# Attention phase of the macaron kernel: spreading the weight loads over the tail of the first expert loop, per-head semaphores for the stacked Q/K tiles, and a later start for the first batch's V projection

A Trainium2 kernel in raw Bass, reviewed for correctness before it was run.

## The reference

~~~python
import numpy as np
import jax
import jax.numpy as jnp
def _softmax(x, axis=-1):
    return jax.nn.softmax(x, axis=axis)
def _gelu(x):
    return jax.nn.gelu(x, approximate=True)
def _silu(x):
    return jax.nn.silu(x)
def _sigmoid(x):
    return jax.nn.sigmoid(x)
def _layernorm(x, axis=-1, eps=1e-05):
    m = jnp.mean(x, axis=axis, keepdims=True)
    v = jnp.var(x, axis=axis, keepdims=True)
    return (x - m) / jnp.sqrt(v + eps)
def _scatter_add(tgt, idx, src, axis=0):
    return tgt.at[idx].add(src)
def _segment_sum(src, seg, n):
    return jax.ops.segment_sum(src, seg, n)
kernel_name = 'mk_macaron_d1_jaxref_r4_af0282'
def setup_inputs(seed: int=0):
    np.random.seed(seed)
    _w = jnp.asarray
    def _L0_attn_setup():
        import jax, jax.numpy as jnp
        import numpy as np
        NUM_HEADS = 16
        LN_EPS = 1e-05
        def _rope(x):
            S, D = (x.shape[-2], x.shape[-1])
            rot = D // 2
            inv_freq = 1.0 / 10000.0 ** (jnp.arange(0, rot, 2, dtype=jnp.float32) / rot)
            ang = jnp.arange(S, dtype=jnp.float32)[:, None] * inv_freq[None, :]
            ang = jnp.repeat(ang, 2, axis=-1)
            cos, sin = (jnp.cos(ang), jnp.sin(ang))
            xr, xp = (x[..., :rot], x[..., rot:])
            x1, x2 = (xr[..., 0::2], xr[..., 1::2])
            rot_half = jnp.stack((-x2, x1), axis=-1).reshape(xr.shape)
            xr = xr * cos + rot_half * sin
            return jnp.concatenate([xr, xp], axis=-1)
        key = jax.random.key(seed)
        k1, k2, k3 = jax.random.split(key, 3)
        B, S, D = (4, 512, 512)
        X = jax.random.normal(k1, (B, S, D), dtype=jnp.float32)
        ln_w = jnp.ones((D,), dtype=jnp.float32)
        ln_b = jnp.zeros((D,), dtype=jnp.float32)
        W_in = jax.random.normal(k2, (D, 3 * D), dtype=jnp.float32) * 0.02
        W_out = jax.random.normal(k3, (D, D), dtype=jnp.float32) * 0.02
        return {'X': X, 'ln_w': ln_w, 'ln_b': ln_b, 'W_in': W_in, 'W_out': W_out}
    _L0_attn_in = _L0_attn_setup()
    def _L0_ffn_setup():
        import jax, jax.numpy as jnp
        import numpy as np
        E, K, H, F = (64, 6, 512, 192)
        G, KG = (8, 4)
        SHARED_F = 192
        SCALE = 2.5
        T = 2 * 256
        CAP = 2 * (T * K // E)
        def _grouped_topk(logits, bias):
            scores = jax.nn.sigmoid(logits.astype(jnp.float32))
            scores_b = scores + bias[None, :]
            gs = scores_b.reshape(-1, G, E // G)
            group_scores = jnp.sum(jax.lax.top_k(gs, 2)[0], axis=-1)
            gidx = jax.lax.top_k(group_scores, KG)[1]
            rows = jnp.arange(group_scores.shape[0])[:, None]
            group_mask = jnp.zeros_like(group_scores).at[rows, gidx].set(1.0)
            score_mask = jnp.repeat(group_mask, E // G, axis=-1) > 0
            tmp = jnp.where(score_mask, scores_b, -jnp.inf)
            topk_ids = jax.lax.top_k(tmp, K)[1]
            topk_w = jnp.take_along_axis(scores, topk_ids, axis=-1)
            topk_w = topk_w / jnp.sum(topk_w, axis=-1, keepdims=True)
            return (topk_w * SCALE, topk_ids)
        def _routed_moe(x, topk_w, topk_ids, w_gate, w_up, w_down):
            Tn = x.shape[0]
            flat_e = topk_ids.reshape(-1)
            order = jnp.argsort(flat_e)
            se = flat_e[order]
            pos = jnp.arange(Tn * K) - jnp.searchsorted(se, se, side='left')
            tok = order // K
            valid = pos < CAP
            slot = jnp.where(valid, pos, CAP)
            buf = jnp.zeros((E, CAP + 1, H), x.dtype).at[se, slot].set(x[tok])[:, :CAP]
            h = jax.nn.silu(jnp.einsum('ech,ehf->ecf', buf, w_gate)) * jnp.einsum('ech,ehf->ecf', buf, w_up)
            out = jnp.einsum('ecf,efh->ech', h, w_down)
            gathered = out[se, jnp.minimum(pos, CAP - 1)] * valid.astype(x.dtype)[:, None]
            w = topk_w.reshape(-1)[order].astype(x.dtype)[:, None]
            return jax.ops.segment_sum(gathered * w, tok, num_segments=Tn)
        key = jax.random.key(seed)
        ks = jax.random.split(key, 9)
        s = 0.02
        return dict(hidden_states=jax.random.normal(ks[0], (2, 256, H), jnp.float32), gate_w=jax.random.normal(ks[1], (H, E), jnp.float32) * s, bias=jax.random.normal(ks[2], (E,), jnp.float32) * s, w_gate=jax.random.normal(ks[3], (E, H, F), jnp.float32) * s, w_up=jax.random.normal(ks[4], (E, H, F), jnp.float32) * s, w_down=jax.random.normal(ks[5], (E, F, H), jnp.float32) * s, ws_gate=jax.random.normal(ks[6], (H, SHARED_F), jnp.float32) * s, ws_up=jax.random.normal(ks[7], (H, SHARED_F), jnp.float32) * s, ws_down=jax.random.normal(ks[8], (SHARED_F, H), jnp.float32) * s)
    _L0_ffn_in = _L0_ffn_setup()
    _d = {'L0_attn_X': _L0_attn_in['X'], 'L0_attn_ln_w': _L0_attn_in['ln_w'], 'L0_attn_ln_b': _L0_attn_in['ln_b'], 'L0_attn_W_in': _L0_attn_in['W_in'], 'L0_attn_W_out': _L0_attn_in['W_out'], 'L0_ffn_gate_w': _L0_ffn_in['gate_w'], 'L0_ffn_bias': _L0_ffn_in['bias'], 'L0_ffn_w_gate': _L0_ffn_in['w_gate'], 'L0_ffn_w_up': _L0_ffn_in['w_up'], 'L0_ffn_w_down': _L0_ffn_in['w_down'], 'L0_ffn_ws_gate': _L0_ffn_in['ws_gate'], 'L0_ffn_ws_up': _L0_ffn_in['ws_up'], 'L0_ffn_ws_down': _L0_ffn_in['ws_down']}
    _x0 = _d['L0_attn_X']
    _d['L0_attn_X'] = jax.random.normal(jax.random.fold_in(jax.random.key(seed), 1), (4, 512, 512), dtype=_x0.dtype)
    del _x0
    return _d
def reference(L0_attn_X, L0_attn_ln_w, L0_attn_ln_b, L0_attn_W_in, L0_attn_W_out, L0_ffn_gate_w, L0_ffn_bias, L0_ffn_w_gate, L0_ffn_w_up, L0_ffn_w_down, L0_ffn_ws_gate, L0_ffn_ws_up, L0_ffn_ws_down):
    def _L0_attn_ref(X, ln_w, ln_b, W_in, W_out):
        import jax, jax.numpy as jnp
        import numpy as np
        NUM_HEADS = 16
        LN_EPS = 1e-05
        def _rope(x):
            S, D = (x.shape[-2], x.shape[-1])
            rot = D // 2
            inv_freq = 1.0 / 10000.0 ** (jnp.arange(0, rot, 2, dtype=jnp.float32) / rot)
            ang = jnp.arange(S, dtype=jnp.float32)[:, None] * inv_freq[None, :]
            ang = jnp.repeat(ang, 2, axis=-1)
            cos, sin = (jnp.cos(ang), jnp.sin(ang))
            xr, xp = (x[..., :rot], x[..., rot:])
            x1, x2 = (xr[..., 0::2], xr[..., 1::2])
            rot_half = jnp.stack((-x2, x1), axis=-1).reshape(xr.shape)
            xr = xr * cos + rot_half * sin
            return jnp.concatenate([xr, xp], axis=-1)
        B, S, D = X.shape
        H = NUM_HEADS
        Dh = D // H
        mu = jnp.mean(X, axis=-1, keepdims=True)
        var = jnp.mean(jnp.square(X - mu), axis=-1, keepdims=True)
        Xn = (X - mu) * jax.lax.rsqrt(var + LN_EPS) * ln_w + ln_b
        qkv = jnp.einsum('bsd,df->bsf', Xn, W_in)
        Q, K, V = jnp.split(qkv, 3, axis=-1)
        Q = Q.reshape(B, S, H, Dh).transpose(0, 2, 1, 3)
        K = K.reshape(B, S, H, Dh).transpose(0, 2, 1, 3)
        V = V.reshape(B, S, H, Dh).transpose(0, 2, 1, 3)
        Q, K = (_rope(Q), _rope(K))
        scores = jnp.einsum('bhqd,bhkd->bhqk', Q, K) / jnp.sqrt(jnp.float32(Dh))
        probs = jax.nn.softmax(scores, axis=-1)
        ctx = jnp.einsum('bhqk,bhkd->bhqd', probs, V)
        ctx = ctx.transpose(0, 2, 1, 3).reshape(B, S, D)
        out = jnp.einsum('bsd,df->bsf', ctx, W_out)
        return out + X
    def _L0_ffn_ref(hidden_states, gate_w, bias, w_gate, w_up, w_down, ws_gate, ws_up, ws_down):
        import jax, jax.numpy as jnp
        import numpy as np
        E, K, H, F = (64, 6, 512, 192)
        G, KG = (8, 4)
        SHARED_F = 192
        SCALE = 2.5
        T = 2 * 256
        CAP = 2 * (T * K // E)
        def _grouped_topk(logits, bias):
            scores = jax.nn.sigmoid(logits.astype(jnp.float32))
            scores_b = scores + bias[None, :]
            gs = scores_b.reshape(-1, G, E // G)
            group_scores = jnp.sum(jax.lax.top_k(gs, 2)[0], axis=-1)
            gidx = jax.lax.top_k(group_scores, KG)[1]
            rows = jnp.arange(group_scores.shape[0])[:, None]
            group_mask = jnp.zeros_like(group_scores).at[rows, gidx].set(1.0)
            score_mask = jnp.repeat(group_mask, E // G, axis=-1) > 0
            tmp = jnp.where(score_mask, scores_b, -jnp.inf)
            topk_ids = jax.lax.top_k(tmp, K)[1]
            topk_w = jnp.take_along_axis(scores, topk_ids, axis=-1)
            topk_w = topk_w / jnp.sum(topk_w, axis=-1, keepdims=True)
            return (topk_w * SCALE, topk_ids)
        def _routed_moe(x, topk_w, topk_ids, w_gate, w_up, w_down):
            Tn = x.shape[0]
            flat_e = topk_ids.reshape(-1)
            order = jnp.argsort(flat_e)
            se = flat_e[order]
            pos = jnp.arange(Tn * K) - jnp.searchsorted(se, se, side='left')
            tok = order // K
            valid = pos < CAP
            slot = jnp.where(valid, pos, CAP)
            buf = jnp.zeros((E, CAP + 1, H), x.dtype).at[se, slot].set(x[tok])[:, :CAP]
            h = jax.nn.silu(jnp.einsum('ech,ehf->ecf', buf, w_gate)) * jnp.einsum('ech,ehf->ecf', buf, w_up)
            out = jnp.einsum('ecf,efh->ech', h, w_down)
            gathered = out[se, jnp.minimum(pos, CAP - 1)] * valid.astype(x.dtype)[:, None]
            w = topk_w.reshape(-1)[order].astype(x.dtype)[:, None]
            return jax.ops.segment_sum(gathered * w, tok, num_segments=Tn)
        orig_shape = hidden_states.shape
        x = hidden_states.reshape(-1, H)
        router_logits = x @ gate_w
        topk_w, topk_ids = _grouped_topk(router_logits, bias)
        y = _routed_moe(x, topk_w, topk_ids, w_gate, w_up, w_down)
        shared = jax.nn.silu(x @ ws_gate) * (x @ ws_up) @ ws_down
        return (y + shared).reshape(orig_shape)
    x = L0_attn_X
    x = x + 0.5 * _L0_ffn_ref(_layernorm(x, axis=-1), L0_ffn_gate_w, L0_ffn_bias, L0_ffn_w_gate, L0_ffn_w_up, L0_ffn_w_down, L0_ffn_ws_gate, L0_ffn_ws_up, L0_ffn_ws_down)
    x = x + _L0_attn_ref(_layernorm(x, axis=-1), L0_attn_ln_w, L0_attn_ln_b, L0_attn_W_in, L0_attn_W_out)
    x = x + 0.5 * _L0_ffn_ref(_layernorm(x, axis=-1), L0_ffn_gate_w, L0_ffn_bias, L0_ffn_w_gate, L0_ffn_w_up, L0_ffn_w_down, L0_ffn_ws_gate, L0_ffn_ws_up, L0_ffn_ws_down)
    return x
_drawn_inputs = setup_inputs
def setup_inputs(seed=0):
    import zlib
    import numpy as np
    out = dict(_drawn_inputs(seed))
    spreads = {'L0_attn_ln_w': (1.0, 0.6), 'L0_attn_ln_b': (0.0, 0.79)}
    factors = {'L0_attn_W_in': 4.945,
     'L0_attn_W_out': 5.042,
     'L0_ffn_gate_w': 3.627,
     'L0_ffn_bias': 6.326,
     'L0_ffn_w_gate': 3.534,
     'L0_ffn_w_up': 3.455,
     'L0_ffn_w_down': 3.468}
    for name, (base, spread) in spreads.items():
        noise = np.random.default_rng([zlib.crc32(name.encode()), seed]).standard_normal(out[name].shape)
        drawn = base * np.exp(spread * noise) if base else spread * noise
        out[name] = jnp.asarray(drawn.astype(out[name].dtype))
    for name, factor in factors.items():
        out[name] = (out[name] * factor).astype(out[name].dtype)
    return out
~~~

## The kernel before

This version passed the check below.

~~~python
from contextlib import ExitStack
import concourse.bass as bass
import numpy as np
from concourse import mybir
F32 = mybir.dt.float32
F32R = mybir.dt.float32r
U32 = mybir.dt.uint32
ALU = mybir.AluOpType
ACT = mybir.ActivationFunctionType
AX = mybir.AxisListType.X
D = 512
T = 2048
NT = 16
B = 4
S = 512
NH = 16
DH = 32
E = 64
K = 6
F = 192
FH = 96
CAP = 96
NG = 8
KG = 4
ROW = D + E
EPS = 1e-5
BIG = 3.0e38
SM = float(1.0 / np.sqrt(np.float32(DH)))
C_ID, C_LM, C_IE, C_TK, C_N = 0, 128, 192, 256, 272
def shape_constants():
    c = np.zeros((128, C_N), np.float32)
    p = np.arange(128)
    c[:, C_ID:C_ID + 128] = np.eye(128)
    g = np.arange(NG)
    c[:, C_LM:C_LM + 64] = (g[None, :] < g[:, None]).astype(np.float32).reshape(1, 64)
    c[:, C_IE:C_IE + 64] = np.arange(E)[None, :]
    c[:, C_TK:C_TK + 16] = T - (np.arange(NT)[None, :] * 128 + p[:, None])
    rot = DH // 2
    inv = (np.float32(1.0) / np.float32(10000.0) ** (np.arange(0, rot, 2, dtype=np.float32) / np.float32(rot))).astype(np.float32)
    ang = np.repeat((np.arange(S, dtype=np.float32)[:, None] * inv[None, :]).astype(np.float32), 2, axis=-1)
    r = np.zeros((DH, 2, S), np.float32)
    r[:, 0, :] = 1.0
    r[:rot, 0, :] = np.cos(ang).T
    r[:rot, 1, :] = np.sin(ang).T * np.where(np.arange(rot) % 2 == 0, -1.0, 1.0)[:, None]
    return c, np.tile(r, (4, 1, 1)).astype(np.float32)
class Queues:
    def __init__(self, nc, ctx):
        self.items = {n: [] for n in ("pe", "act", "dve", "pool", "sp")}
        self.sem = {n: ctx.enter_context(nc.semaphore("done_" + n)) for n in self.items}
        self.count = dict.fromkeys(self.items, 0)
        self.dma_count = {}
        self.dma_last = {}
    def op(self, eng, fn, *waits):
        self.count[eng] += 1
        self.items[eng].append((fn, waits, self.sem[eng], 1))
        return ("done_" + eng, self.sem[eng], self.count[eng])
    def quiet(self, eng, fn, *waits):
        self.items[eng].append((fn, waits, None, 0))
    def dma(self, eng, name, sem, fn, *waits):
        self.dma_count[name] = self.dma_count.get(name, 0) + 16
        self.items[eng].append((fn, waits, sem, 16))
        self.dma_last[name] = (name, sem, self.dma_count[name])
        return self.dma_last[name]
    def wait(self, eng, *waits):
        self.items[eng].append((None, waits, None, 0))
    def all_done(self):
        return [("done_" + n, self.sem[n], v) for n, v in self.count.items() if v] + list(self.dma_last.values())
    def emit(self, eng, e):
        seen = {}
        for fn, waits, sem, by in self.items[eng]:
            for w in waits:
                for name, s, v in (w if isinstance(w, list) else [w]):
                    if seen.get(name, 0) < v:
                        e.wait_ge(s, v)
                        seen[name] = v
            if fn is not None:
                ins = fn(e)
                if sem is not None:
                    ins.then_inc(sem, by)
def macaron_kernel(nc, X_in, ln_w, ln_b, W_in, W_out, gate_w, bias, w_gate, w_up, w_down,
                   ws_gate, ws_up, ws_down, consts, rope, out):
    x_rows = X_in.rearrange("b s d -> (b s) d")
    o_rows = out.rearrange("b s d -> (b s) d")
    with ExitStack() as ctx:
        base = 16 * 1024 + 128
        names = {}
        def at(name, off, shape, dt=F32):
            names[name] = names.get(name, 0) + 1
            return nc.alloc_sbuf_tensor_at(f"{name}_{names[name]}", shape, dt, offset=base + off)
        def sem(name):
            return ctx.enter_context(nc.semaphore(name))
        KB = 1024
        X = at("X", 0, [128, NT, D])
        cst = at("cst", 32 * KB, [128, C_N])
        biasb = at("biasb", 34 * KB + 512, [128, E])
        lnw = at("lnw", 34 * KB + 768, [128, 4])
        lnb = at("lnb", 34 * KB + 800, [128, 4])
        gw = at("gw", 35 * KB, [128, 4, E])
        wsgu = at("wsgu", 36 * KB, [128, 4, 2, F])
        wsd = at("wsd", 42 * KB, [128, 2, D])
        A0 = 46 * KB
        ident = cst[:, C_ID:C_ID + 128]
        ps = [ctx.enter_context(nc.psum_tensor(f"ps{i}", [128, 2, 512], F32)) for i in range(4)]
        def bank(i):
            return ps[i // 2][:, i % 2, :]
        q = Queues(nc, ctx)
        op, dma = q.op, q.dma
        s_x = [sem(f"s_x{g}") for g in range(4)]
        s_c = sem("s_c")
        s_ln = sem("s_ln")
        s_fw = sem("s_fw")
        s_gw = sem("s_gw")
        s_aw = sem("s_aw")
        AW = 156 * KB
        win = at("win", AW, [128, 4, 3 * D])
        wout = at("wout", AW + 24 * KB, [128, 4, D])
        rp = at("rp", AW + 32 * KB, [128, 2, S])
        tx = [dma("sp", f"x{g}", s_x[g], lambda e, g=g: e.dma_start(
            X[:, 4 * g:4 * g + 4, :], x_rows[512 * g:512 * g + 512, :].rearrange("(i p) d -> p i d", p=128)))
            for g in range(4)]
        tc = dma("act", "c", s_c, lambda e: e.dma_start(cst[:, :], consts))
        tc = dma("act", "c", s_c, lambda e: e.dma_start(biasb[:, :], bias.partition_broadcast(128)))
        tln = dma("act", "ln", s_ln, lambda e: e.dma_start(lnw[:, :], ln_w.rearrange("(p c) -> p c", c=4)))
        tln = dma("act", "ln", s_ln, lambda e: e.dma_start(lnb[:, :], ln_b.rearrange("(p c) -> p c", c=4)))
        t_x = [tx[i // 4] for i in range(NT)]
        def rstd(src_var, ve, sq, r, t, wait):
            a = op("dve", lambda e: e.tensor_scalar(ve, src_var, EPS, None, ALU.add), wait)
            b = op("act", lambda e: e.activation(sq, ve, ACT.Sqrt), a)
            c = op("dve", lambda e: e.reciprocal(r, sq), b)
            c = op("dve", lambda e: e.tensor_tensor(t, r, r, ALU.mult), c)
            c = op("dve", lambda e: e.tensor_tensor(t, t, ve, ALU.mult), c)
            c = op("dve", lambda e: e.tensor_scalar(t, t, -0.5, 1.5, ALU.mult, ALU.add), c)
            return op("dve", lambda e: e.tensor_tensor(r, r, t, ALU.mult), c)
        def ffn(n, t_x, y):
            NR, NB = 7, 6
            ring = [(at("gu", A0 + r * 10 * KB, [128, 4, 2, F]), at("wd", A0 + r * 10 * KB + 6 * KB, [FH, 2, D]))
                    for r in range(NR)]
            A1 = A0 + 70 * KB
            xnT = at("xnT", A1, [128, 4, T])
            XN = at("XN", A1 + 32 * KB, [128, 4, D])
            buf = [at("buf", A1 + j * 2304, [CAP, ROW]) for j in range(NB)]
            o = A1 + NB * 2304
            bufT = [at("bufT", o + j * 1536, [128, 4, CAP]) for j in range(2)]
            sg = [at("sg", o + 3072 + j * 768, [FH, 2, CAP]) for j in range(2)]
            hT = [at("hT", o + 4608 + j * 768, [FH, 2, CAP]) for j in range(2)]
            osb = [at("osb", o + 6144 + j * 2048, [CAP, D]) for j in range(3)]
            A2 = A1 + 40 * KB
            R = [at(f"R{j}", A2 + 4 * KB * j, [128, NT, E]) for j in range(7)]
            keyT = at("keyT", A2 + 32 * KB, [128, T // 2])
            sgs = at("sgs", A2 + 36 * KB, [FH, 2, S])
            hTs = [at("hTs", A2 + 40 * KB, [FH, 2, S]), at("hTs", A2 + 4 * KB, [FH, 2, S])]
            A3 = A2 + 44 * KB
            BS = at("BS", A3, [128, NT, 6])
            MV = at("MV", A3 + 384, [128, NT, 2])
            VE = at("VE", A3 + 512, [128, NT])
            SQ = at("SQ", A3 + 576, [128, NT])
            RS = at("RS", A3 + 640, [128, NT])
            TM = at("TM", A3 + 704, [128, NT])
            V8 = at("V8", A3 + 768, [128, NT, 8])
            I8 = at("I8", A3 + 1280, [128, NT, 8], U32)
            i6 = at("i6", A3 + 2304, [128, NT])
            den = at("den", A3 + 2368, [128, NT])
            lst = at("lst", A3 + 2432, [128, CAP])
            cand = at("cand", A3 + 2816, [E, 2 * CAP])
            first = at("first", A3 + 3584, [E, CAP])
            tok = at("tok", A3 + 3968, [CAP, E], U32)
            tokf = at("tokf", A3 + 4224, [CAP, E])
            assert A3 + 4480 <= 207 * KB
            xn_d = nc.dram_tensor(f"xn_d{n}", [T, ROW], F32, kind="Internal").ap()
            s_ring = [sem(f"s_ring{n}_{r}") for r in range(NR)]
            s_xn = [sem(f"s_xn{n}_{r}") for r in range(4)]
            s_w = sem(f"s_w{n}")
            s_buf = [sem(f"s_buf{n}_{r}") for r in range(NB)]
            s_out = sem(f"s_out{n}")
            s_y = sem(f"s_y{n}")
            def load(x, *waits):
                gu, wd = ring[x % NR]
                nm, s = f"ring{n}_{x % NR}", s_ring[x % NR]
                dma("sp", nm, s, lambda e: e.dma_start(gu[:, :, 0, :], w_gate[x].rearrange("(p c) f -> p c f", c=4)), *waits)
                dma("sp", nm, s, lambda e: e.dma_start(gu[:, :, 1, :], w_up[x].rearrange("(p c) f -> p c f", c=4)))
                return dma("sp", nm, s, lambda e: e.dma_start(wd[:, :, :], w_down[x].rearrange("(c p) h -> p c h", c=2)))
            tgw = dma("act", "gw", s_gw, lambda e: e.dma_start(gw[:, :, :], gate_w.rearrange("(p c) n -> p c n", c=4)))
            tfw = dma("act", "fw", s_fw, lambda e: e.dma_start(wsgu[:, :, 0, :], ws_gate.rearrange("(p c) n -> p c n", c=4)))
            tfw = dma("act", "fw", s_fw, lambda e: e.dma_start(wsgu[:, :, 1, :], ws_up.rearrange("(p c) n -> p c n", c=4)))
            tfw = dma("act", "fw", s_fw, lambda e: e.dma_start(wsd[0:FH, :, :], ws_down.rearrange("(c p) n -> p c n", c=2)))
            tb, tr, tt, t_evT, t_lg, t_xnd = {}, {}, {}, {}, {}, {}
            def stats(g):
                gs = slice(4 * g, 4 * g + 4)
                for i in range(4 * g, 4 * g + 4):
                    tb[i] = op("dve", lambda e, i=i: e.bn_stats(BS[:, i, :], X[:, i, :]), t_x[i])
                for i in range(4 * g, 4 * g + 4):
                    tb[i] = op("dve", lambda e, i=i: e.bn_aggr(MV[:, i, :], BS[:, i, :]), tb[i])
                tr[g] = rstd(MV[:, gs, 1], VE[:, gs], SQ[:, gs], RS[:, gs], TM[:, gs], tb[4 * g + 3])
            def tile(i):
                w = [t_evT[i - 4], t_xnd[i - 4]] if i >= 4 else []
                tn = op("dve", lambda e: e.tensor_scalar(XN[:, i % 4, :], X[:, i, :], MV[:, i, 0:1], RS[:, i:i + 1],
                                                         ALU.subtract, ALU.mult), tr[i // 4], *w)
                t_xnd[i] = dma("sp", f"xn{n}_{i % 4}", s_xn[i % 4], lambda e: e.dma_start(
                    xn_d[128 * i:128 * i + 128, 0:D], XN[:, i % 4, :]), tn)
                w = [t_evT[i - 2]] if i >= 2 else []
                for c in range(4):
                    tt[i] = op("pe", lambda e, c=c: e.transpose(bank(i % 2)[:, 128 * c:128 * c + 128], XN[:, i % 4, c:D:4], ident),
                               tn, tc, *w)
                t_evT[i] = op("act", lambda e: e.copy(xnT[:, :, 128 * i:128 * i + 128],
                                                      bank(i % 2).rearrange("p (c t) -> p c t", c=4)), tt[i])
            def logits(i):
                for c in range(4):
                    t_lg[i] = op("pe", lambda e, c=c: e.matmul(
                        bank(2 + i // 8)[:, 64 * (i % 8):64 * (i % 8) + 64],
                        xnT[:, c, 128 * i:128 * i + 128], gw[:, c, :], start=(c == 0), stop=(c == 3)), t_evT[i], tgw)
            for g in range(3):
                stats(g)
            for g in range(4):
                if g == 1:
                    stats(3)
                for i in range(4 * g, 4 * g + 4):
                    tile(i)
                    if i:
                        logits(i - 1)
            logits(NT - 1)
            t_ring = {x: load(x, t_x) for x in range(NR)}
            t_hs, t_up, t_sh, t_dn, t_shc, w_out = {}, {}, {}, {}, {}, []
            def shared_up(gq):
                w = [t_hs[gq - 1]] if gq else []
                for j in range(4):
                    for c in range(4):
                        t_up[gq] = op("pe", lambda e, j=j, c=c: e.matmul(
                            bank(4 + j)[0:FH, :], wsgu[:, c, j // 2, FH * (j % 2):FH * (j % 2) + FH],
                            xnT[:, c, S * gq:S * gq + S], start=(c == 0), stop=(c == 3)), tfw, t_evT[4 * gq + 3], *w)
            t_si = {}
            def shared_silu(gq):
                w = [t_hs[gq - 1]] if gq else []
                t_si[gq] = op("act", lambda e: e.activation(sgs[:, :, :], ps[2][0:FH, :, :], ACT.Silu), t_up[gq], *w)
            def shared_mul(gq):
                w = [t_dn[gq - 2]] if gq >= 2 else []
                t_hs[gq] = op("dve", lambda e: e.tensor_tensor(hTs[gq % 2][:, :, :], sgs[:, :, :], ps[3][0:FH, :, :], ALU.mult), t_si[gq], *w)
            def shared_down(gq):
                for j in range(4):
                    i = 4 * gq + j
                    w = [t_shc[i - 2]] if i >= 2 else [t_evT[NT - 1]]
                    for h in range(2):
                        t_dn[gq] = op("pe", lambda e, j=j, i=i, h=h: e.matmul(
                            bank(i % 2), hTs[gq % 2][:, h, 128 * j:128 * j + 128], wsd[0:FH, h, :],
                            start=(h == 0), stop=(h == 1)), t_hs[gq], *w)
                    w = [t_sh[i - 4]] if i >= 4 else [t_xnd[NT - 4 + i]]
                    t_shc[i] = op("act", lambda e, i=i: e.activation(XN[:, i % 4, :], bank(i % 2), ACT.Copy, scale=0.5), t_dn[gq], *w)
                    t_sh[i] = op("pool", lambda e, i=i: e.tensor_tensor(X[:, i, :], X[:, i, :], XN[:, i % 4, :], ALU.add), t_shc[i])
                    w_out.append(dma("act", f"y{n}", s_y, lambda e, i=i: e.dma_start(y[128 * i:128 * i + 128, :], X[:, i, :]), t_sh[i]))
            SC, SB, P1, P2, SEL, W, P3 = [r[:, :, :] for r in R]
            flat = lambda ap: ap.rearrange("p i e -> p (i e)")
            grp = lambda ap: ap.rearrange("p i (g j) -> p (i g) j", j=8)
            bE = lambda ap: ap.unsqueeze(2).to_broadcast([128, NT, E])
            cE = lambda o: cst[:, o:o + 64].unsqueeze(1).to_broadcast([128, NT, E])
            dv = lambda fn, *w: op("dve", fn, *w)
            TT = lambda o, a, b, f: (lambda e: e.tensor_tensor(o, a, b, f))
            shared_up(0)
            t_sc = op("act", lambda e: e.activation(SC.rearrange("p (a i) e -> p a (i e)", a=2), ps[1][:, :, :], ACT.Sigmoid), t_lg[NT - 1])
            shared_silu(0)
            t = dv(TT(SB, SC, biasb[:, :].unsqueeze(1).to_broadcast([128, NT, E]), ALU.add), t_sc, tc)
            s8 = grp(SB)
            part = lambda ap, o, m, j: flat(ap)[:, o:o + m * j].rearrange("p (m j) -> p m j", j=j)
            h1, l1 = part(P1, 0, 128, 4), part(P1, 512, 128, 4)
            h2, l2, u2 = part(P2, 0, 128, 2), part(P2, 256, 128, 2), part(P2, 512, 128, 2)
            h3, l3, u3, gsum, rank, msk, neg = (flat(P3)[:, 128 * j:128 * j + 128] for j in range(7))
            dv(TT(h1, s8[:, :, 0::2], s8[:, :, 1::2], ALU.max), t)
            t = dv(TT(l1, s8[:, :, 0::2], s8[:, :, 1::2], ALU.min), t)
            dv(TT(h2, h1[:, :, 0::2], h1[:, :, 1::2], ALU.max), t)
            dv(TT(l2, h1[:, :, 0::2], h1[:, :, 1::2], ALU.min), t)
            t = dv(TT(u2, l1[:, :, 0::2], l1[:, :, 1::2], ALU.max), t)
            t = dv(TT(l2, l2, u2, ALU.max), t)
            dv(TT(h3, h2[:, :, 0], h2[:, :, 1], ALU.max), t)
            dv(TT(l3, h2[:, :, 0], h2[:, :, 1], ALU.min), t)
            t = dv(TT(u3, l2[:, :, 0], l2[:, :, 1], ALU.max), t)
            t = dv(TT(l3, l3, u3, ALU.max), t)
            t = dv(TT(gsum, h3, l3, ALU.add), t)
            G3 = gsum.rearrange("p (i g) -> p i g", g=NG)
            ga = G3.unsqueeze(2).to_broadcast([128, NT, NG, NG])
            gb = G3.unsqueeze(3).to_broadcast([128, NT, NG, NG])
            r4 = lambda ap: ap.rearrange("p i (g j) -> p i g j", j=NG)
            dv(TT(r4(P1), ga, gb, ALU.is_gt), t)
            t = dv(TT(r4(P2), ga, gb, ALU.is_equal), t)
            t = dv(TT(P2, P2, cE(C_LM), ALU.mult), t)
            t = dv(TT(P1, P1, P2, ALU.add), t)
            t = dv(lambda e: e.tensor_reduce(rank, grp(P1), AX, ALU.add), t)
            t = dv(lambda e: e.tensor_scalar(msk, rank, float(KG), None, ALU.is_lt), t)
            t = dv(lambda e: e.tensor_scalar(neg, msk, BIG, -BIG, ALU.mult, ALU.add), t)
            bg = lambda ap: ap.unsqueeze(2).to_broadcast([128, 128, 8])
            t = dv(TT(grp(P1), s8, bg(msk), ALU.mult), t)
            t = dv(TT(grp(P1), grp(P1), bg(neg), ALU.add), t)
            shared_mul(0)
            shared_up(1)
            shared_silu(1)
            for i in range(NT):
                tv = dv(lambda e, i=i: e.max(V8[:, i, :], P1[:, i, :]), t)
            for i in range(NT):
                ti = dv(lambda e, i=i: e.max_index(I8[:, i, :], V8[:, i, :], P1[:, i, :]), tv)
            t = dv(lambda e: e.tensor_copy(i6[:, :], I8[:, :, K - 1]), ti)
            dv(TT(P2, cE(C_IE), bE(i6[:, :]), ALU.is_le), t)
            t = dv(TT(SEL, P1, bE(V8[:, :, K - 1]), ALU.is_equal), t)
            t3 = dv(TT(P3, P1, bE(V8[:, :, K - 1]), ALU.is_gt), t)
            t = dv(TT(P2, P2, SEL, ALU.mult), t)
            t_sel = dv(TT(SEL, P2, P3, ALU.add), t, t3)
            t_key = dv(lambda e: e.scalar_tensor_tensor(
                out=P1, in0=SEL, scalar=float(T), in1=cst[:, C_TK:C_TK + 16].unsqueeze(2).to_broadcast([128, NT, E]),
                op0=ALU.mult, op1=ALU.add), t_sel)
            for i in range(8):
                tp = op("pe", lambda e, i=i: e.transpose(bank(2 + i // 4)[:, 128 * (i % 4):128 * (i % 4) + 128],
                                                         flat(P1)[:, 128 * i:128 * i + 128], ident), t_key, t_sc)
            shared_down(0)
            t = dv(TT(P2, SC, SEL, ALU.mult), t_sel)
            t = dv(lambda e: e.tensor_reduce(den[:, :], P2, AX, ALU.add), t)
            t = dv(lambda e: e.reciprocal(den[:, :], den[:, :]), t)
            t = dv(lambda e: e.scalar_tensor_tensor(out=W, in0=P2, scalar=1.25, in1=bE(den[:, :]), op0=ALU.mult, op1=ALU.mult), t)
            t_wd = dma("act", f"w{n}", s_w, lambda e: e.dma_start(xn_d[:, D:ROW].rearrange("(i p) e -> p i e", p=128), W), t)
            t_kT = dv(lambda e: e.tensor_copy(keyT[:, :].rearrange("p (a b) -> p a b", a=2), ps[1][:, :, :]), tp)
            shared_mul(1)
            shared_up(2)
            shared_silu(2)
            shared_down(1)
            t = t_kT
            for r in range(CAP // 8):
                t = dv(lambda e, r=r: e.max(lst[:, 8 * r:8 * r + 8], keyT[:, :]), t)
                if r < CAP // 8 - 1:
                    t = dv(lambda e, r=r: e.match_replace(keyT[:, :], lst[:, 8 * r:8 * r + 8], keyT[:, :], 0.0), t)
                if r == 6:
                    shared_mul(2)
                    shared_up(3)
                    shared_silu(3)
            dv(lambda e: e.tensor_copy(cand[:, 0:CAP], lst[0:E, :]), t)
            t = dv(lambda e: e.tensor_copy(cand[:, CAP:2 * CAP], lst[E:128, :]), t)
            for r in range(CAP // 8):
                t = dv(lambda e, r=r: e.max(first[:, 8 * r:8 * r + 8], cand[:, :]), t)
                if r < CAP // 8 - 1:
                    t = dv(lambda e, r=r: e.match_replace(cand[:, :], first[:, 8 * r:8 * r + 8], cand[:, :], 0.0), t)
            tp = op("pe", lambda e: e.transpose(bank(2)[0:CAP, 0:E], first[:, :], cst[0:E, C_ID:C_ID + E]), t, t_kT)
            t = dv(lambda e: e.tensor_scalar(tokf[:, :], bank(2)[0:CAP, 0:E], float(T), float(T), ALU.is_gt, ALU.mult), tp)
            t_tok = dv(lambda e: e.scalar_tensor_tensor(out=tok[:, :], in0=tokf[:, :], scalar=float(T), in1=bank(2)[0:CAP, 0:E],
                                                        op0=ALU.add, op1=ALU.subtract), t)
            shared_mul(3)
            t_buf, t_bT, t_gu, t_h, t_d, t_ev, t_out = {}, {}, {}, {}, {}, {}, {}
            def gather(x):
                w = [t_ev[x - NB]] if x >= NB else [t_tok, t_wd, t_up[3]] + [t_xnd[i] for i in range(NT - 4, NT)]
                t_buf[x] = dma("pool", f"buf{n}_{x % NB}", s_buf[x % NB], lambda e: e.indirect_dma_start(
                    out=buf[x % NB][:, :], out_offset=None, in_=xn_d, in_offset=bass.IndirectOffsetOnAxis(ap=tok[:, x:x + 1], axis=0),
                    bounds_check=T - 1, oob_is_err=True), *w)
            for x in range(NB):
                gather(x)
            shared_down(2)
            shared_down(3)
            for st in range(E + 2):
                x = st
                if x < E:
                    w = [t_bT[x - 2]] if x >= 2 else [t_shc[NT - 1]]
                    for c in range(4):
                        tt = op("pe", lambda e, x=x, c=c: e.transpose(bank(x % 2)[:, CAP * c:CAP * c + CAP],
                                                                      buf[x % NB][:, c:D:4], cst[0:CAP, C_ID:C_ID + CAP]), t_buf[x], *w)
                    w = [t_gu[x - 2]] if x >= 2 else []
                    t_bT[x] = op("act", lambda e, x=x: e.copy(bufT[x % 2][:, :, :], bank(x % 2)[:, 0:4 * CAP].rearrange("p (c t) -> p c t", c=4)), tt, *w)
                x = st - 1
                if 0 <= x < E:
                    gu, wd = ring[x % NR]
                    w = [t_h[x - 2]] if x >= 2 else []
                    for j in range(4):
                        for c in range(4):
                            t_gu[x] = op("pe", lambda e, x=x, gu=gu, j=j, c=c: e.matmul(
                                bank(2 + x % 2)[0:FH, CAP * j:CAP * j + CAP], gu[:, c, j // 2, FH * (j % 2):FH * (j % 2) + FH],
                                bufT[x % 2][:, c, :], start=(c == 0), stop=(c == 3)), t_bT[x], t_ring[x], *w)
                    w = [t_h[x - 2]] if x >= 2 else []
                    a = op("act", lambda e, x=x: e.activation(sg[x % 2][:, :, :].rearrange("p a b -> p (a b)"),
                                                              bank(2 + x % 2)[0:FH, 0:2 * CAP], ACT.Silu), t_gu[x], *w)
                    w = [t_d[x - 2]] if x >= 2 else []
                    t_h[x] = op("dve", lambda e, x=x: e.tensor_tensor(
                        hT[x % 2][:, :, :].rearrange("p a b -> p (a b)"), sg[x % 2][:, :, :].rearrange("p a b -> p (a b)"),
                        bank(2 + x % 2)[0:FH, 2 * CAP:4 * CAP], ALU.mult), a, *w)
                x = st - 2
                if 0 <= x < E:
                    gu, wd = ring[x % NR]
                    w = [t_ev[x - 2]] if x >= 2 else [t_hs[3]]
                    for h in range(2):
                        t_d[x] = op("pe", lambda e, x=x, wd=wd, h=h: e.matmul(bank(4 + x % 2)[0:CAP, :], hT[x % 2][:, h, :], wd[:, h, :],
                                                                            start=(h == 0), stop=(h == 1)), t_h[x], *w)
                    w = [t_out[x - 3]] if x >= 3 else []
                    t_ev[x] = op("dve", lambda e, x=x: e.tensor_scalar(osb[x % 3][:, :], bank(4 + x % 2)[0:CAP, :],
                                                                       buf[x % NB][:, D + x:D + x + 1], None, ALU.mult), t_d[x], *w)
                    if x + NB < E:
                        gather(x + NB)
                    t_out[x] = dma("pool", f"out{n}", s_out, lambda e, x=x: e.indirect_dma_start(
                        out=y, out_offset=bass.IndirectOffsetOnAxis(ap=tok[:, x:x + 1], axis=0), in_=osb[x % 3][:, :], in_offset=None,
                        bounds_check=T - 1, oob_is_err=True, compute_op=ALU.add), t_ev[x], *(w_out[-1:] if x == 0 else [t_out[x - 1]]))
                    if x + NR < E:
                        t_ring[x + NR] = load(x + NR, t_d[x])
                    elif x + NR == E and n == 0:
                        attention_weights(t_tok, t_wd)
            return t_out[E - 1]
        taw = []
        def attention_weights(*waits):
            dma("sp", "aw", s_aw, lambda e: e.dma_start(win[:, :, :], W_in.rearrange("(p c) n -> p c n", c=4)), *waits)
            dma("sp", "aw", s_aw, lambda e: e.dma_start(wout[:, :, :], W_out.rearrange("(c p) n -> p c n", c=4)))
            taw.append(dma("sp", "aw", s_aw, lambda e: e.dma_start(rp[:, :, :], rope)))
        def phase():
            done = q.all_done()
            for n in q.items:
                q.wait(n, done)
        def attention(t_x, taw):
            AT = 35 * KB
            St = [at("St", AT + 16 * KB * j, [98, 2, 4, S], F32R) for j in range(3)]
            xT = [at("xT", AT + 48 * KB + 8 * KB * j, [128, 4, S]) for j in range(2)]
            V = [at("V", AT + 64 * KB + 8 * KB * j, [128, 4, D]) for j in range(2)]
            NP = 12
            PT = [at("PT", AT + 80 * KB + 2 * KB * j, [128, S]) for j in range(NP)]
            HI = at("HI", AT + 104 * KB, [128, 2, S], F32R)
            LO = at("LO", AT + 108 * KB, [128, 2, S])
            cT = at("cT", AT + 112 * KB, [128, 4, S])
            o = AW + 36 * KB
            mh = at("mh", o, [4, 2, S], F32R)
            t2 = at("t2", o + 4 * KB, [128, 2, S])
            ZH = [at("ZH", o + 8 * KB + 2 * KB * j, [128, D]) for j in range(2)]
            RD = at("RD", o + 12 * KB, [128, S])
            o += 14 * KB
            on = at("on", o, [128, 32])
            Mx = at("Mx", o + 128, [128, 4, 4])
            BS = at("BS", o + 192, [128, 4, 6])
            MV = at("MV", o + 288, [128, 4, 2])
            VE, SQ, RS, TM, R2, OP, NM = [at("sm", o + 320 + 32 * j, [128, 4])[:, :] for j in range(7)]
            s_st = [sem(f"s_st{j}") for j in range(3)]
            s_m = [sem(f"s_m{j}") for j in range(3)]
            NU = 4 * B
            t_on = op("dve", lambda e: e.memset(on[:, :], 1.0))
            for j in range(3):
                t_st1 = op("pool", lambda e, j=j: e.memset(St[j][96:98, 1, :, :].bitcast(F32), 1.0))
            q.wait("pool", t_st1)
            free = [None, None]
            turn = [0]
            def take():
                turn[0] += 1
                j = turn[0] % 2
                return j, ([free[j]] if free[j] else [])
            t_stat, t_xT, t_V, t_hl, t_st, t_max, t_md, t_rows = {}, {}, {}, {}, {}, {}, {}, {}
            t_zh, t_xz, t_P, t_ST, t_exp, t_pv, t_nrm, t_O, t_xo, t_Vmm = {}, {}, {}, {}, {}, {}, {}, {}, {}, {}
            got = lambda d, k: [d[k]] if k in d else []
            def stats(b):
                for j in range(4):
                    t = op("dve", lambda e, j=j: e.bn_stats(BS[:, j, :], X[:, 4 * b + j, :]), t_x[4 * b + j])
                for j in range(4):
                    t = op("dve", lambda e, j=j: e.bn_aggr(MV[:, j, :], BS[:, j, :]), t, *got(t_xz, 4 * b - 1))
                t = rstd(MV[:, :, 1], VE, SQ, RS, TM, t)
                t = op("dve", lambda e: e.tensor_tensor(R2, RS, RS, ALU.mult), t)
                t = op("dve", lambda e: e.tensor_tensor(R2, R2, MV[:, :, 1], ALU.mult), t)
                op("dve", lambda e: e.tensor_scalar(OP, RS, 1.0, None, ALU.add), t)
                t3 = op("dve", lambda e: e.scalar_tensor_tensor(out=NM, in0=MV[:, :, 0], scalar=-1.0, in1=RS, op0=ALU.mult, op1=ALU.mult), t)
                u = rstd(R2, VE, SQ, R2, TM, t3)
                t_stat[b] = op("dve", lambda e: e.tensor_tensor(R2, R2, RS, ALU.mult), u)
            def center(i):
                j = i % 4
                z = ZH[i % 2]
                t_zh[i] = op("dve", lambda e: e.tensor_scalar(z[:, :], X[:, i, :], MV[:, j, 0:1], R2[:, j:j + 1], ALU.subtract, ALU.mult),
                             t_stat[i // 4], *got(t_xT, i - 2))
                t_xz[i] = op("dve", lambda e: e.tensor_scalar(X[:, i, :], X[:, i, :], OP[:, j:j + 1], NM[:, j:j + 1], ALU.mult, ALU.add), t_zh[i])
            def tile(i):
                b, j = i // 4, i % 4
                z = ZH[i % 2]
                bk, w = take()
                for c in range(4):
                    t = op("pe", lambda e, c=c: e.transpose(bank(bk)[:, 128 * c:128 * c + 128], z[:, c:D:4], ident), t_zh[i], *w)
                for c in range(4):
                    t_xT[i] = op("act", lambda e, c=c: e.activation(
                        xT[b % 2][:, c, 128 * j:128 * j + 128], bank(bk)[:, 128 * c:128 * c + 128], ACT.Identity,
                        bias=lnb[:, c:c + 1], scale=lnw[:, c:c + 1]), t, tln, *got(t_P, 4 * b - 5), *got(t_Vmm, 4 * b - 5))
                free[bk] = t_xT[i]
            held = {}
            def value(i, half):
                b, j = i // 4, i % 4
                if half == 0:
                    held["V"] = take()
                bk, w = held["V"]
                for c in (2 * half, 2 * half + 1):
                    t_Vmm[i] = op("pe", lambda e, c=c: e.matmul(bank(bk), xT[b % 2][:, c, 128 * j:128 * j + 128], win[:, c, 2 * D:3 * D],
                                                                start=(c == 0), stop=(c == 3)), t_xT[i], taw, *w)
                if half:
                    t_V[i] = op("act", lambda e: e.copy(V[b % 2][:, j, :], bank(bk)), t_Vmm[i], *got(t_pv, (4 * b - 5, 3)))
                    free[bk] = t_V[i]
            def project(u, k, half):
                b, g = u // 4, u % 4
                col = D * k + 128 * g
                if half == 0:
                    held["P"] = take()
                bk, w = held["P"]
                for c in (2 * half, 2 * half + 1):
                    t_P[u] = op("pe", lambda e, c=c: e.matmul(bank(bk), win[:, c, col:col + 128], xT[b % 2][:, c, :],
                                                              start=(c == 0), stop=(c == 3)), t_xT[4 * b + 3], taw, *w)
                if not half:
                    return
                w = got(t_st, u - 1)
                a = op("dve", lambda e: e.stream_shuffle(t2[:, k, :], bank(bk), [i ^ 1 for i in range(32)]), t_P[u], *got(t_hl, (u - 1, k)))
                a = op("pool", lambda e: e.tensor_tensor(t2[:, k, :], t2[:, k, :], rp[:, 1, :], ALU.mult), a, taw)
                free[bk] = d = op("dve", lambda e: e.tensor_tensor(LO[:, k, :], bank(bk), rp[:, 0, :], ALU.mult), t_P[u], taw, *w)
                t_hl[u, k] = op("pool", lambda e: e.tensor_tensor(LO[:, k, :], LO[:, k, :], t2[:, k, :], ALU.add), d, a)
            def split(u, k):
                h = op("act", lambda e: e.copy(HI[:, k, :], LO[:, k, :]), t_hl[u, k], *got(t_st, u - 1))
                t_hl[u] = op("dve", lambda e: e.tensor_tensor(LO[:, k, :].bitcast(F32R), LO[:, k, :], HI[:, k, :].bitcast(F32), ALU.subtract), h)
            def stack(u):
                d = St[u % 3]
                w = got(t_ST, u - 3)
                q_, k_ = slice(0, 1), slice(1, 2)
                for j in range(4):
                    for s_, src, x in ((0, HI, slice(0, 2)), (1, HI, q_), (1, LO, k_), (2, LO, q_), (2, HI, k_)):
                        v = src[32 * j:32 * j + 32, x, :]
                        v = v.bitcast(F32) if src is HI else v
                        t_st[u] = dma("sp", f"st{u % 3}", s_st[u % 3], lambda e, j=j, s_=s_, v=v, x=x: e.dma_start(
                            d[32 * s_:32 * s_ + 32, x, j, :].bitcast(F32), v), t_hl[u], *w)
            def scores(u, j):
                d, hl, qt = St[u % 3], j // 4, j % 4
                n = 16 * u + j
                bk = 4 + j % 2
                t = op("pe", lambda e: e.matmul(bank(bk), d[0:96, 0, hl, 128 * qt:128 * qt + 128], d[0:96, 1, hl, :],
                                                start=True, stop=True), t_st[u], *got(t_max, n - 2))
                t_max[n] = op("dve", lambda e: e.tensor_reduce(Mx[:, qt, hl:hl + 1], bank(bk), AX, ALU.max, negate=True), t, *got(t_rows, u - 1))
            def rows(u):
                bk, w = take()
                for qt in range(4):
                    t_rows[u] = op("pe", lambda e, qt=qt: e.transpose(bank(bk)[0:4, 128 * qt:128 * qt + 128], Mx[:, qt, :], ident),
                                   t_max[16 * u + 15], *w)
                a = op("act", lambda e: e.copy(mh[:, 0, :], bank(bk)[0:4, :]), t_rows[u], *got(t_md, u - 1))
                free[bk] = d = op("dve", lambda e: e.tensor_tensor(mh[:, 1, :], bank(bk)[0:4, :], mh[:, 0, :].bitcast(F32), ALU.subtract), a)
                for j in range(2):
                    t_md[u] = dma("sp", f"m{u % 3}", s_m[u % 3], lambda e, j=j: e.dma_start(
                        St[u % 3][96 + j:97 + j, 0, :, :].bitcast(F32), mh[:, j, :].bitcast(F32)), d, *got(t_ST, u - 3))
            def expo(u, j):
                d, hl, kt = St[u % 3], j % 4, j // 4
                n = 16 * u + j
                bk = 2 + j % 2
                t_ST[u] = op("pe", lambda e: e.matmul(bank(bk), d[0:98, 1, hl, 128 * kt:128 * kt + 128], d[0:98, 0, hl, :],
                                                      start=True, stop=True), t_st[u], t_md[u], t_st1, *got(t_exp, n - 2))
                m = n - NP
                t_exp[n] = op("act", lambda e: e.activation(PT[n % NP][:, :], bank(bk), ACT.Exp, scale=SM), t_ST[u],
                              *(got(t_pv, (m // 16, m % 16 // 4)) if m >= 0 else []))
            def weigh(u, kt, what):
                b = u // 4
                for hl in range(4):
                    n = 16 * u + 4 * kt + hl
                    h = 4 * (u % 4) + hl
                    lhs = V[b % 2][:, kt, DH * h:DH * h + DH] if what == 0 else on[:, :]
                    t_pv[u, kt] = op("pe", lambda e, hl=hl, lhs=lhs, n=n: e.matmul(
                        ps[3][32 * hl:32 * hl + 32, what, :], lhs, PT[n % NP][:, :], start=(kt == 0), stop=(kt == 3),
                        tile_position=(0, 32 * hl), skip_group_check=True),
                        t_exp[n], t_V[4 * b + kt], t_on, *got(t_nrm, u - 1))
            def norm(u, k):
                c = slice(128 * k, 128 * k + 128)
                r = op("dve", lambda e: e.reciprocal(RD[:, c], ps[3][:, 1, c]), t_pv[u, 3])
                if k == 3:
                    t_nrm[u] = op("dve", lambda e: e.tensor_tensor(cT[:, u % 4, :], ps[3][:, 0, :], RD[:, :], ALU.mult), r, *got(t_O, u // 4 - 1))
            def result(i):
                b, j = i // 4, i % 4
                bk, w = take()
                for c in range(4):
                    t_O[b] = op("pe", lambda e, c=c: e.matmul(bank(bk), cT[:, c, 128 * j:128 * j + 128], wout[:, c, :],
                                                              start=(c == 0), stop=(c == 3)), t_nrm[4 * b + 3], taw, *w)
                free[bk] = t_xo[i] = op("dve", lambda e: e.tensor_tensor(X[:, i, :], X[:, i, :], bank(bk), ALU.add), t_O[b], t_xz[i])
            stats(0)
            for i in range(4):
                center(i)
                tile(i)
                value(i, 0)
                value(i, 1)
            for u in range(-2, NU + 1):
                now, nxt, far, back = 0 <= u < NU, 0 <= u + 1 < NU, 0 <= u + 2 < NU, 0 <= u - 1 < NU
                if (u + 6) % 4 == 0 and 0 < (u + 6) // 4 < B:
                    stats((u + 6) // 4)
                new = 4 <= u + 6 < NT
                val = 4 <= u + 4 < NT
                b4 = u - 4 if u >= 4 and u % 4 == 0 else None
                ex, sc = 0, 0
                for j in range(16):
                    if now:
                        while ex < 16 and ex * 14 <= 15 * (j - 1):
                            expo(u, ex)
                            ex += 1
                    if nxt:
                        while sc < 16 and sc * 13 <= 16 * j:
                            scores(u + 1, sc)
                            sc += 1
                    if far and j in (0, 1, 4, 5):
                        project(u + 2, j // 4, j % 4)
                    if far and j in (3, 7):
                        split(u + 2, j // 7)
                    if far and j == 8:
                        stack(u + 2)
                    if back and j in (2, 3):
                        weigh(u - 1, 3, j - 2)
                    if back and j in (4, 5, 6, 7):
                        norm(u - 1, j - 4)
                    if now and j in (8, 9, 11, 12, 14, 15):
                        weigh(u, (j - 8) // 3, (j - 8) % 3)
                    if val and j in (6, 7):
                        value(u + 4, j - 6)
                    if new and j == 7:
                        center(u + 6)
                    if nxt and j == 13:
                        rows(u + 1)
                    if new and j == 10:
                        tile(u + 6)
                    if b4 is not None and j in (8, 10, 12, 14):
                        result(b4 + (j - 8) // 2)
            return [t_xo[i] for i in range(NT)]
        y_d = nc.dram_tensor("y_d", [T, D], F32, kind="Internal").ap()
        t_y = ffn(0, t_x, y_d)
        phase()
        s_y = [sem(f"s_yx{g}") for g in range(4)]
        t_x = [dma("sp", f"yx{g}", s_y[g], lambda e, g=g: e.dma_start(
            X[:, 4 * g:4 * g + 4, :], y_d[512 * g:512 * g + 512, :].rearrange("(i p) d -> p i d", p=128)), t_y) for g in range(4)]
        t_x = attention([t_x[i // 4] for i in range(NT)], taw)
        phase()
        t_y = ffn(1, t_x, o_rows)
        q.wait("pool", t_y)
        block = ctx.enter_context(nc.Block())
        block.sync(lambda e: q.emit("sp", e))
        block.scalar(lambda e: q.emit("act", e))
        block.vector(lambda e: q.emit("dve", e))
        block.gpsimd(lambda e: q.emit("pool", e))
        block.tensor(lambda e: q.emit("pe", e))
_INS = ["L0_attn_X", "L0_attn_ln_w", "L0_attn_ln_b", "L0_attn_W_in", "L0_attn_W_out", "L0_ffn_gate_w", "L0_ffn_bias",
        "L0_ffn_w_gate", "L0_ffn_w_up", "L0_ffn_w_down", "L0_ffn_ws_gate", "L0_ffn_ws_up", "L0_ffn_ws_down"]
def kernel(**inputs):
    import concourse.bacc as bacc
    from concourse.bass_utils import run_bass_kernel_spmd
    nc = bacc.Bacc("TRN2", target_bir_lowering=False, num_devices=1)
    given = {n: np.ascontiguousarray(inputs[n]) for n in _INS}
    given["consts"], given["rope"] = shape_constants()
    arrays, args = {}, []
    for n, a in given.items():
        arrays["in_" + n] = a
        args.append(nc.dram_tensor("in_" + n, a.shape, mybir.dt.from_np(a.dtype), kind="ExternalInput").ap())
    args.append(nc.dram_tensor("out_0", (B, S, D), F32, kind="ExternalOutput").ap())
    macaron_kernel(nc, *args)
    r = run_bass_kernel_spmd(nc, [arrays], core_ids=[0])
    return r.results[0]["out_0"]
~~~

## The change

The change shortens the way into the attention phase. The attention weights are fetched in six pieces, one after each of the last expert steps, instead of three large transfers issued together. Each stacked Q/K buffer gets one semaphore per head, so that the score matmuls of a head can start once that head's five copies have landed. The V projections of the first four tiles move behind the first Q/K projection, so the first unit's rotary and stacking work starts sooner.

~~~diff
--- before.py
+++ after.py
@@ -388,16 +388,23 @@
                         out=y, out_offset=bass.IndirectOffsetOnAxis(ap=tok[:, x:x + 1], axis=0), in_=osb[x % 3][:, :], in_offset=None,
                         bounds_check=T - 1, oob_is_err=True, compute_op=ALU.add), t_ev[x], *(w_out[-1:] if x == 0 else [t_out[x - 1]]))
                     if x + NR < E:
                         t_ring[x + NR] = load(x + NR, t_d[x])
-                    elif x + NR == E and n == 0:
-                        attention_weights(t_tok, t_wd)
+                    elif n == 0:
+                        attention_weights(x + NR - E, t_d[x], t_tok, t_wd)
             return t_out[E - 1]
         taw = []
-        def attention_weights(*waits):
-            dma("sp", "aw", s_aw, lambda e: e.dma_start(win[:, :, :], W_in.rearrange("(p c) n -> p c n", c=4)), *waits)
-            dma("sp", "aw", s_aw, lambda e: e.dma_start(wout[:, :, :], W_out.rearrange("(c p) n -> p c n", c=4)))
-            taw.append(dma("sp", "aw", s_aw, lambda e: e.dma_start(rp[:, :, :], rope)))
+        def attention_weights(k, *waits):
+            if k < 4:
+                parts = [(win[:, k, :], W_in.rearrange("(p c) n -> p c n", c=4)[:, k, :])]
+            elif k == 4:
+                parts = [(rp[:, :, :], rope)]
+            elif k == 5:
+                parts = [(wout[:, :, :], W_out.rearrange("(c p) n -> p c n", c=4))]
+            else:
+                parts = []
+            for d, v in parts:
+                taw[:] = [dma("sp", "aw", s_aw, lambda e: e.dma_start(d, v), *waits)]
         def phase():
             done = q.all_done()
             for n in q.items:
                 q.wait(n, done)
@@ -421,9 +428,9 @@
             Mx = at("Mx", o + 128, [128, 4, 4])
             BS = at("BS", o + 192, [128, 4, 6])
             MV = at("MV", o + 288, [128, 4, 2])
             VE, SQ, RS, TM, R2, OP, NM = [at("sm", o + 320 + 32 * j, [128, 4])[:, :] for j in range(7)]
-            s_st = [sem(f"s_st{j}") for j in range(3)]
+            s_st = [[sem(f"s_st{j}_{h}") for h in range(4)] for j in range(3)]
             s_m = [sem(f"s_m{j}") for j in range(3)]
             NU = 4 * B
             t_on = op("dve", lambda e: e.memset(on[:, :], 1.0))
             for j in range(3):
@@ -501,20 +508,22 @@
             def stack(u):
                 d = St[u % 3]
                 w = got(t_ST, u - 3)
                 q_, k_ = slice(0, 1), slice(1, 2)
+                t_st[u] = []
                 for j in range(4):
                     for s_, src, x in ((0, HI, slice(0, 2)), (1, HI, q_), (1, LO, k_), (2, LO, q_), (2, HI, k_)):
                         v = src[32 * j:32 * j + 32, x, :]
                         v = v.bitcast(F32) if src is HI else v
-                        t_st[u] = dma("sp", f"st{u % 3}", s_st[u % 3], lambda e, j=j, s_=s_, v=v, x=x: e.dma_start(
+                        t = dma("sp", f"st{u % 3}_{j}", s_st[u % 3][j], lambda e, j=j, s_=s_, v=v, x=x: e.dma_start(
                             d[32 * s_:32 * s_ + 32, x, j, :].bitcast(F32), v), t_hl[u], *w)
+                    t_st[u].append(t)
             def scores(u, j):
                 d, hl, qt = St[u % 3], j // 4, j % 4
                 n = 16 * u + j
                 bk = 4 + j % 2
                 t = op("pe", lambda e: e.matmul(bank(bk), d[0:96, 0, hl, 128 * qt:128 * qt + 128], d[0:96, 1, hl, :],
-                                                start=True, stop=True), t_st[u], *got(t_max, n - 2))
+                                                start=True, stop=True), t_st[u][hl], *got(t_max, n - 2))
                 t_max[n] = op("dve", lambda e: e.tensor_reduce(Mx[:, qt, hl:hl + 1], bank(bk), AX, ALU.max, negate=True), t, *got(t_rows, u - 1))
             def rows(u):
                 bk, w = take()
                 for qt in range(4):
@@ -559,10 +568,8 @@
             stats(0)
             for i in range(4):
                 center(i)
                 tile(i)
-                value(i, 0)
-                value(i, 1)
             for u in range(-2, NU + 1):
                 now, nxt, far, back = 0 <= u < NU, 0 <= u + 1 < NU, 0 <= u + 2 < NU, 0 <= u - 1 < NU
                 if (u + 6) % 4 == 0 and 0 < (u + 6) // 4 < B:
                     stats((u + 6) // 4)
@@ -584,8 +591,11 @@
                     if far and j in (3, 7):
                         split(u + 2, j // 7)
                     if far and j == 8:
                         stack(u + 2)
+                    if u == -2 and j in (8, 9, 10, 11):
+                        value(j - 8, 0)
+                        value(j - 8, 1)
                     if back and j in (2, 3):
                         weigh(u - 1, 3, j - 2)
                     if back and j in (4, 5, 6, 7):
                         norm(u - 1, j - 4)
~~~

## The check

The check is the build for the chip, then a run in the instruction-level simulator with its race detector on. The run must end, and the outputs must be finite and agree with the reference within bounds. The ways it can end:

A. it passes
B. a data race: two accesses to the same memory (SBUF, PSUM or DRAM) that nothing orders, a PSUM bank conflict among them
C. a semaphore race: a wait that different increments can meet, or an increment or clear that is not ordered with a wait and can change what the wait sees
D. deadlock or hang: instructions wait on each other for ever, whether the build finds the cycle, the simulator stops, or the run times out
E. NaN or inf turns up in an output or on the way
F. wrong values: finite, but they differ from the reference by more than the check allows
G. a read of memory that was never written or still holds another tile's data, or an access out of bounds
H. the build refuses the kernel: no space, an operand or instruction that the hardware rules do not allow, or a check of the builder such as low-precision accumulation
I. the chip stops the program with an error

## The review, before the run

**Weight loads over FFN scratch.** `win` covers 156–180 KB, `wout` 180–188 KB and `rp` 188–192 KB. Underneath lie `R[0..6]` (156–184), `hTs[1]` (160–164) and `keyT` (188–192). `sgs` starts at 192 KB and `XN` ends at 156 KB, so neither is touched.

- The DVE readers of `R` and `keyT` precede `t_tok`.
- The store of `W` is `t_wd`.
- The PE reads of `hTs[1]` in `shared_down(3)` come before every expert `t_d[x]` in PE order.
- All three are waited on in `attention_weights(x + NR - E, t_d[x], t_tok, t_wd)`, and each piece is issued no earlier than before.

**Pieces and counts.** The branch runs for x = 57..63, so k = 0..6. Four `win` slices, `rp` and `wout` make six DMAs, and k = 6 does nothing. `s_aw` therefore ends at 96.

`taw[:] = [...]` keeps only the last token, worth 96, which needs all six. `phase()` also waits for it through `dma_last`. The lambda captures `d` and `v` late, but each call has its own scope and at most one part, so the binding is right. The `(p c)` layout is the same on both sides, and integer indexing of a rearranged AP is already used in `h2[:, :, 0]`.

**Per-head stack semaphores.** For each head j, `stack` issues five DMAs that cover partitions 0–95 of both halves of `d[:, x, j, :]`. `scores` reads only `d[0:96, 0, hl, ...]` and `d[0:96, 1, hl, :]` and waits on `t_st[u][hl]`. The index is the same head.

Each use adds 80 to its semaphore. `stack(u)` waits for `t_ST[u-3]`, and that matmul waited on all four heads of u-3, so a later use cannot satisfy an earlier wait.

The other users are `project`, `split` and `expo`. They receive the whole list of four, and `emit` accepts a list as a wait. HI and LO are thus not overwritten before all 20 copies have read them.

**Concurrent head traffic.** This place deserves the least trust. Head 0's matmul may now run while head 1's copy writes `d[0:32, 0:2, 1, :]`. Per partition that copy covers bytes 2–4 KB and 10–12 KB; the matmul reads within 0–2 KB and 8–10 KB. The bytes are disjoint, though a bounding interval of the copy would overlap.

The passing version already has this kind of overlap: ACT writes the strided `xnT[:, :, 128 * i:...]` while PE reads tile i-1 in `logits`. Byte-disjoint interleaved accesses of this kind in SBUF are therefore evidently not reported.

**V projection move.** At u = -2, `value(0..3)` are issued at j = 8..11, with `tile(4)` after `value(2)`. The banks from `take()` run:
- tiles 0–3: 1, 0, 1, 0
- project: 1, 0
- value 0, 1, 2: 1, 0, 1
- tile 4: 0
- value 3: 1

Each take waits on that bank's last reader through `free`. The project pair finishes at j = 5 and each value pair is issued back to back, so no held bank is taken twice. In later trips the held pairs (j = 0–1, 4–5, 6–7) still have no take between their halves.

`t_V[0..3]` exist before `weigh(0, ...)` at u = 0. `xT[0]` is rewritten by `tile(8)` at u = 2, which waits for `t_P[3]` and `t_Vmm[3]`; both have been issued by then. `tile(4)` writes `xT[1]`, which the values do not read.

**Deadlock.** Every wait names an operation issued earlier in program construction, and the engine queues keep that order, so no cycle can form. SP has no further loads in that FFN behind the weight pieces.

**Space and build.** No buffer moved. Named semaphores go from 64 to 73, below the 256 on the core, of which some are reserved. Names such as `s_st0_0` do not collide.

**Numerics and initialisation.** The arithmetic and the order within every accumulation are unchanged. `win`, `wout` and `rp` are each fully written before attention.

Chances: A 93%, B 3%, C 1%, D 1%, E 0.3%, F 0.7%, G 0.4%, H 0.5%, I 0.1%.

Forecast: A

## The result

The version passed the check.

## Which parts matter

Each of these was run through the same check:

- the change without its part at lines 392 to 399 (from `elif x + NR == E and n == 0:`) of the kernel before: passed the check
- the change without its part at lines 516 to 516 (from `start=True, stop=True), t_st[u], *got(t_max, n - 2))`) of the kernel before: passed the check

## Why

**Weight pieces.** They land on FFN scratch: `win`, `wout` and `rp` cover 156–192 KB, where `R`, `hTs[1]` and `keyT` lived. The call `attention_weights(x + NR - E, t_d[x], t_tok, t_wd)` waits for the routing work, the store of `W`, and a PE matmul later than `shared_down(3)`.

The waits are also backed by queue order. These loads sit on SP behind `load(63)`, which waits for `t_d[56]`, and that matmul depends on gathers that waited for `t_tok` and `t_wd`.

On the reading side `phase()` does the main work. Every engine waits for `q.all_done()`, which holds the last `aw` token. Six DMAs make that token 96, and 96 cannot be reached until all six have completed.

The slip that lay closest is the closure `lambda e: e.dma_start(d, v)`. It binds `d` and `v` late, and it is right because each call has at most one part. Two parts in one call would have loaded the second twice and the first never, with the count still at 96 (not run).

**Per-head stack semaphores.** `scores` waits for `t_st[u][hl]` and reads only head `hl` of `d`. Each head has its own semaphore, raised by 80 per use through five DMAs, and the wait asks for the full total.

Use u of a buffer cannot meet the wait of use u-3 too early. `stack(u)` first waits for `got(t_ST, u - 3)`, the last `expo` matmul of that use, which in turn waited for all four heads.

The slip here would have been to keep one semaphore per buffer and wait for the count reached after head 0's copies. DMAs do not complete in issue order, so another head's increments could have met that wait (not run). The DMA page of the Trainium skill describes this hazard for in-flight DMAs that share one semaphore.

`project`, `split` and `expo` still receive all four tokens, since `emit` unpacks a list. `HI` and `LO` are therefore kept until all 20 copies are done.

**Matmul of one head beside copies of another.** The byte ranges are disjoint: for head 1 the copies write 2–4 KB and 10–12 KB, and head 0 reads within 0–2 KB and 8–10 KB. The check accepted this.

**V projections.** At u = -2, `value(0)` to `value(3)` run at j = 8 to 11. Both halves are issued back to back, so nothing takes that bank while it is held, and `free[bk]` orders the next user.

`weigh(0, ...)` indexes `t_V` directly, so a `value` placed too late would fail while the program is built. The wait of `tile(8)` on `got(t_Vmm, 4 * b - 5)` is different: a missing key yields no wait at all. It holds because `value(3)` is issued at u = -2 and `tile(8)` at u = 2.

**What the runs show.** Without the part at lines 392 to 399 the kernel passed, and with `scores` waiting for `t_st[u]` again it passed. Neither of these parts is needed for the other changes to pass the check. The V move and the per-head semaphores were present in both runs and were not taken out separately. No run shows whether a head's matmul really overlapped another head's copies in time, nor whether the kernel got faster.

## On a chip

No chip run is shown, so the gain in time and the real overlap of copies with score matmuls remain open. The Trainium skill's SBUF page says DMA and engine ports are separate, so that overlap should cost no port contention; the byte ranges in the code are what keep it correct.

## The review in hindsight

The forecast was right. The deciding step was the treatment of the per-head semaphores: 80 per use, the `t_ST[u-3]` wait before reuse, the matching head index, and the full list for `project`, `split` and `expo`. The byte ranges then closed the question of disjointness, and the existing `xnT` overlap between ACT and PE was a fair precedent for what the check reports, though it sets two engines against each other and not a DMA against an engine. The run with `t_st[u]` restored also passed, so nothing else depended on the shorter wait.

One omission is real but harmless. For the scratch under the weights the review says "The DVE readers of `R` and `keyT` precede `t_tok`". It does not name the PE transposes that read `flat(P1)`, which is `R[2]` at 164–168 KB and under `win`. They are ordered, because `t_kT` waits for `tp` and precedes `t_tok` on DVE, and `t_d[x]` comes later on PE.

The late binding of `d` and `v`, the easiest slip in the new function, was spotted and closed correctly.

## What to carry to other kernels

When one completion wait is split into finer ones, give each part its own semaphore, wait for its full total, and check that whatever overwrites the source buffers or reads all parts still waits for all of them, and that the next use of a semaphore is not started before its earlier waits have passed or its issuer has itself waited for the earlier total. A partial count on a semaphore shared by DMAs in flight together does not tell which bytes have landed. When work is moved in program order, look at helpers such as `got`, which turn a missing token into no wait, and at lambdas that bind loop variables late.
